# A change to a kernel

A Trainium2 kernel in raw Bass. Each change is traced through the code before it is run; then its result is given, and at the end why.

## The inputs

From the reference program:

~~~python
kernel_name = 'mk_vit_tower_d4_tok_img1024_r4_225faa'
~~~

The reference program's inputs, by name, type and shape:

~~~text
x: float32 [32, 3, 96, 96]
L0_tok_weight: float32 [256, 768]
L0_tok_class_token: float32 [1, 1, 256]
L0_tok_pos_embedding: float32 [1, 1, 256]
L0_attn_Wq: float32 [256, 256]
L0_attn_Wk: float32 [256, 256]
L0_attn_Wv: float32 [256, 256]
L0_attn_u: float32 [16, 16]
L0_attn_v: float32 [16, 16]
L0_attn_Wo: float32 [256, 256]
L0_attn_bo: float32 [256]
L0_ffn_w1: float32 [1024, 256]
L0_ffn_conv_w: float32 [1024, 1, 3]
L0_ffn_conv_b: float32 [1024]
L0_ffn_w2: float32 [256, 1024]
L1_attn_W1: float32 [256, 256]
L1_attn_b1: float32 [256]
L1_attn_W2: float32 [16, 256]
L1_attn_b2: float32 [16]
L1_attn_W3: float32 [16, 256]
L1_attn_b3: float32 [16]
L1_attn_A: float32 [256, 16]
L1_ffn_W1: float32 [4, 256, 1024]
L1_ffn_b1: float32 [4, 1024]
L1_ffn_W2: float32 [4, 1024, 256]
L1_ffn_b2: float32 [4, 256]
L1_ffn_Wu: float32 [256, 1]
L1_ffn_bu: float32 [1]
L2_attn_W_in: float32 [256, 1024]
L2_attn_conv_w: float32 [4, 1, 512]
L2_attn_conv_b: float32 [512]
L2_attn_W_x: float32 [512, 96]
L2_attn_W_dt: float32 [64, 512]
L2_attn_b_dt: float32 [512]
L2_attn_A_log: float32 [512, 16]
L2_attn_D: float32 [512]
L2_attn_W_out: float32 [512, 256]
L2_ffn_router_w: float32 [256, 16]
L2_ffn_gate_w: float32 [16, 256, 256]
L2_ffn_up_w: float32 [16, 256, 256]
L2_ffn_down_w: float32 [16, 256, 256]
L3_attn_w_ln1: float32 [256]
L3_attn_w_ln2: float32 [256]
L3_attn_W_qkvz: float32 [256, 3072]
L3_attn_W_ba: float32 [256, 16]
L3_attn_conv_w: float32 [2048, 4]
L3_attn_dt_bias: float32 [8]
L3_attn_A_log: float32 [8]
L3_attn_gate_norm_w: float32 [128]
L3_attn_W_out: float32 [1024, 256]
L3_attn_W_router: float32 [256, 8]
L3_attn_W_gate_e: float32 [8, 256, 128]
L3_attn_W_up_e: float32 [8, 256, 128]
L3_attn_W_down_e: float32 [8, 128, 256]
L3_ffn_w_ln1: float32 [256]
L3_ffn_Wq: float32 [256, 1024]
L3_ffn_Wkva: float32 [256, 64]
L3_ffn_Wkvb: float32 [32, 512]
L3_ffn_Wo: float32 [1024, 256]
L3_ffn_w_ln2: float32 [256]
L3_ffn_Wgate: float32 [256, 8]
L3_ffn_expert_bias: float32 [8]
L3_ffn_Wg: float32 [8, 256, 128]
L3_ffn_Wu: float32 [8, 256, 128]
L3_ffn_Wd: float32 [8, 128, 256]
L3_ffn_sWg: float32 [1, 256, 128]
L3_ffn_sWu: float32 [1, 256, 128]
L3_ffn_sWd: float32 [1, 128, 256]
~~~

## The kernel

This version passes the check below. Parts that the changes do not touch are left out, as marked.

~~~python
import math
from contextlib import ExitStack
import concourse.bass as bass
import numpy as np
from concourse import mybir
ALU = mybir.AluOpType
ACT = mybir.ActivationFunctionType
F32 = mybir.dt.float32
F32R = mybir.dt.float32r
BF16 = mybir.dt.bfloat16
U32 = mybir.dt.uint32
X = mybir.AxisListType.X
P = 128
B, S, D = 32, 37, 256
G = 3
TT = G * S
NT = 11
T = NT * TT
KC = D // P
NCH = 3
CH = T // NCH
BANK = 512
ROUND = 12582912.0
def sems(nc, stack, names):
    made = {n: nc.alloc_semaphore(n) for n in names.split()}
    for sem in made.values():
        nc.gpsimd.nop().then_inc(sem, 1)
    nc.all_engine_barrier()
    stack.callback(lambda: nc.clear_and_free_semaphores(list(made.values())))
    return made
def bufs(nc, stack):
    def sb(name, shape, dt=F32):
        return stack.enter_context(nc.sbuf_tensor(name, shape, dt))
# ... lines 34 to 36 left out
def chain(eng, sem, at=0):
# ... lines 38 to 44 left out
def flat2(ap):
    return ap.rearrange("p a d -> p (a d)")
def span(i, n):
    return slice(i * n, (i + 1) * n) if isinstance(i, int) else bass.ds(i * n if n > 1 else i, n)
def norm_transpose(nc, name, h, xT, ident, eps, center, w_dram=None, w_plus=0.0, x_tok=None, turn=True,
                   loads=()):
    with ExitStack() as stack:
        sb, ps = bufs(nc, stack)
# ... lines 53 to 138 left out
        def _(act):
# ... lines 140 to 152 left out
            for g, (a, b) in enumerate(groups):
                act.wait_ge(s["turned"], KC * g + 3)
                nc.scalar.activation(xT[:, 1, a * TT:b * TT], pt[:, NCH + g, 0:(b - a) * TT], ACT.Copy,
                                     scale=w[:, 1:2] if w_dram is not None else 1.0).then_inc(s["done"], 1)
def stage_tok(nc, d, h, ident):
    DIN = 768
    NK = DIN // P
    with ExitStack() as stack:
        sb, ps = bufs(nc, stack)
# ... lines 162 to 173 left out
        add = sb("tok_addend", [TT, NT, D])
# ... lines 175 to 200 left out
        def _(act):
# ... lines 202 to 211 left out
            def scaled(i):
                nc.scalar.activation(flat2(x[:, span(i, 1), :]), flat2(x[:, span(i, 1), :]), ACT.Copy,
                                     scale=r[:, span(i, 1)]).then_inc(s["tok_xr"], 1)
# ... lines 215 to 239 left out
        def _(pe):
# ... lines 241 to 244 left out
            def turn(i):
                pe.wait_ge(s["tok_q_ready"], i + 2)
                pe.wait_ge(s["tok_qT"], i + 1)
                one = flat2(qb[:, span(i, 1), :])
# ... lines 249 to 252 left out
            def product(i):
                pe.wait_ge(s["tok_qT"], i + 2)
                pe.wait_ge(s["tok_hdone"], i + 1)
                one = flat2(qT[:, span(i, 1), :])
# ... lines 257 to 266 left out
        def _(dve):
# ... lines 268 to 291 left out
            def rounded(i):
                dve.wait_ge(s["tok_xr"], i + 2)
                one = flat2(x[:, span(i, 1), :])
# ... lines 295 to 297 left out
            def add(i):
                dve.wait_ge(s["tok_mm"], i + 2)
                ht = flat2(h[:, span(i, 1), :])
                nc.vector.scalar_tensor_tensor(ht, po[0:TT, 0:D], inv[:, span(i, 1)], ht, ALU.mult, ALU.add
                                               ).then_inc(s["tok_hdone"], 1)
# ... lines 303 to 310 left out
def stage_attn0(nc, d, h, xT, ident):
    H, HG = 16, 8
    QG = 4
    NB = H // QG
    W = QG * S
    PG = (H + G - 1) // G
    with ExitStack() as stack:
        sb, ps = bufs(nc, stack)
# ... lines 319 to 357 left out
        def _(pe):
# ... lines 359 to 420 left out
            def project(i):
                pe.wait_ge(s["a_oT"], i + 2)
                for g in range(PG):
                    m = min(G, H - G * g) * 16
                    last = nc.tensor.matmul(psT[0:TT, 1, 0:D], oT[0:m, g, :], wo[0:m, g, :],
                                            start=(g == 0), stop=(g == PG - 1))
                last.then_inc(s["a_out_mm"], 1)
# ... lines 428 to 439 left out
        def _(act):
# ... lines 441 to 446 left out
            with act.Fori(0, NT) as i:
                act.wait_ge(s["a_max"], i + 2)
                act.wait_ge(s["a_turned"], i + 1)
                nc.scalar.activation(e[:, :, :], m1[:, :, :, :].rearrange("p b h j -> p (b h) j"), ACT.Exp,
                                     scale=0.25).then_inc(s["a_exp"], 1)
# ... lines 452 to 454 left out
                nc.scalar.activation(pT[:, 4, :], psT[0:TT, 1, 0:TT], ACT.Copy).then_inc(s["a_v2"], 1)
                nc.scalar.activation(pT[0:S, 5, :], psT[0:S, 1, TT:2 * TT], ACT.Copy).then_inc(s["a_v2"], 1)
# ... lines 457 to 461 left out
                nc.scalar.activation(oT[0:16, 5, :], psT[0:16, 1, TT:2 * TT], ACT.Copy).then_inc(s["a_oT"], 1)
# ... lines 463 to 486 left out
        def _(dve):
            dve.wait_ge(s["a_zero"], 2)
            n = 0
            for w in range(2):
                for c in range(KC):
                    for t in range(NCH):
                        dve.wait_ge(s["a_qk_mm"], n + 2)
                        src = psS[:, n % 4, 0:CH]
                        at = slice(t * CH, (t + 1) * CH)
# ... lines 496 to 504 left out
            def rotate(i):
# ... lines 506 to 511 left out
                for m in range(2):
                    at = bass.ds(i * TT + m, TT)
# ... lines 514 to 520 left out
            def softmax(i):
                dve.wait_ge(s["a_scores"], i + 2)
                dve.wait_ge(s["a_exp"], i + 1)
                part = [psS[0:TT, :, m * W:(m + 1) * W].rearrange("p b (h j) -> p b h j", j=S) for m in range(3)]
# ... lines 525 to 553 left out
            def add(i):
                dve.wait_ge(s["a_out_mm"], i + 2)
                link(nc.vector.tensor_tensor(tmp[:, :], psT[0:TT, 1, 0:D], bo[:, :], ALU.add))
                ht = h[:, i, :] if isinstance(i, int) else flat2(h[:, bass.ds(i, 1), :])
                nc.vector.tensor_tensor(ht, ht, tmp[:, :], ALU.add).then_inc(s["a_hdone"], 1)
# ... lines 559 to 607 left out
def stage_ffn0(nc, d, h, xT, ident):
# ... lines 609 to 611 left out
    with ExitStack() as stack:
        sb, ps = bufs(nc, stack)
# ... lines 614 to 620 left out
        s = sems(nc, stack, "f_v f_v2 f_v3 f_ones f_wsum f_wtot f_wq f_xq f_turned f_qT f_diag f_bc_mm f_bc "
# ... lines 622 to 636 left out
        bc = sb("f_bcb", [P, T])
# ... lines 638 to 651 left out
        def _(act):
# ... lines 653 to 664 left out
            def first_tap(c, u):
                act.wait_ge(s["f_hp"], 3 * c + 4)
                act.wait_ge(s["f_silu"], c)
                nc.scalar.activation(acc[u][:, :, :], hp[u][:, :, 0:S], ACT.Identity, scale=flat2(cw[:, span(c, 1), 0:1]),
                                     bias=cb[:, span(c, 1)]).then_inc(s["f_conv1"], 1)
# ... lines 670 to 741 left out
        def _(dve):
# ... lines 743 to 789 left out
            def largest(c):
                dve.wait_ge(s["f_silu"], c + 2)
                dve.wait_ge(s["f_amax"], c + 1)
                one = flat2(act1[:, span(c, 1), :])
                link2(nc.vector.scalar_tensor_tensor(amax[:, :], one, -1.0, amax[:, :], ALU.mult, ALU.max))
                nc.vector.tensor_tensor(amax[:, :], one, amax[:, :], ALU.max).then_inc(s["f_amax"], 1)
# ... lines 796 to 822 left out
            for g, (a, b) in enumerate(groups):
                nc.vector.tensor_copy(bc[:, a * TT:b * TT], pm[:, g, 0:(b - a) * TT]).then_inc(s["f_bc2"], 1)
            def add(g):
                for n in range(*groups[g]):
                    dve.wait_ge(s["f_out_mm"], n + 2)
                    nc.vector.scalar_tensor_tensor(h[:, n, :], pm[0:TT, n % NCH, 0:D], inv[:, n:n + 1], h[:, n, :],
                                                   ALU.mult, ALU.add).then_inc(s["f_hdone"], 1)
            for g, (a, b) in enumerate(groups):
                part = act1[:, :, a * TT:b * TT]
# ... lines 832 to 852 left out
def projected(nc, name, xT, layer, dst):
    w, bias, n = layer
    with ExitStack() as stack:
        _, ps = bufs(nc, stack)
        s = sems(nc, stack, f"{name}_mm {name}_done")
# ... lines 858 to 882 left out
def stage_gate1(nc, d, h, xT, ident):
    N = 16
    W = D + 2 * N
    with ExitStack() as stack:
        sb, ps = bufs(nc, stack)
# ... lines 888 to 892 left out
        s = sems(nc, stack, "g_v g_abs g_exp g_ln")
# ... lines 894 to 896 left out
        bc = sb("g_bc", [TT, NT, N])
# ... lines 898 to 900 left out
        def _(act):
            nc.scalar.activation(e[:, :, :], pre[:, :, 0:D], ACT.Abs).then_inc(s["g_abs"], 1)
            act.wait_ge(s["g_abs"], 2)
            nc.scalar.activation(e[:, :, :], e[:, :, :], ACT.Exp, scale=-1.0).then_inc(s["g_exp"], 1)
# ... lines 905 to 921 left out
def split_x(nc, name, xT, xh, xl):
    with ExitStack() as stack:
        s = sems(nc, stack, f"{name}_high {name}_low")
        block = stack.enter_context(nc.Block())
        @block.scalar
        def _(act):
            for k in range(KC):
                nc.scalar.activation(xh[:, k, :], xT[:, k, :], ACT.Copy).then_inc(s[f"{name}_high"], 1)
# ... lines 930 to 938 left out
def experts(nc, name, w_dram, w0, gates, xh, xl, h, E, U, FC, gated, up_bias=None):
    I = FC * P
    NU = 2 if gated else 1
    UPW = NU * KC * I
# ... lines 943 to 947 left out
    LAG = 1 if FC > 2 else 2
    RB = min(2, (U + 1) // 2)
    with ExitStack() as stack:
        sb, ps = bufs(nc, stack)
# ... lines 952 to 954 left out
        made = sems(nc, stack, " ".join(f"{name}_{k}" for k in names))
# ... lines 956 to 959 left out
        HW = (LAG + 1) * 4 * TT if LAG == 1 else T
# ... lines 961 to 971 left out
        units = [(u, g) for u in range(U) for g in range(3)]
# ... lines 973 to 982 left out
        def slot(t, u, g):
            bank, half = divmod(t - GROUPS[g][0], 2)
            return po[0:TT, (u * 3 + g) % 2 * 2 + bank, half * D:(half + 1) * D]
# ... lines 986 to 1009 left out
        def _(pe):
            def up(i, u, g):
                lo, hi = GROUPS[g]
                N = (hi - lo) * TT
# ... lines 1014 to 1018 left out
                for f in range(FC):
                    n = g * FC + f
                    pe.wait_ge(s["prod"], e * UP + n + 1)
                    for m in range(NU):
                        dst = pu[:, (n + u * UP) % 2, m, 0:N]
                        for k in range(KC):
                            at = (m * KC + k) * I + f * P
# ... lines 1026 to 1031 left out
            def down(i, u, g):
# ... lines 1033 to 1035 left out
                for t in range(lo, hi):
# ... lines 1037 to 1043 left out
                    for f in range(FC):
                        at = UPW + f * D
# ... lines 1046 to 1071 left out
        def _(act):
            def weights(i, u):
# ... lines 1074 to 1076 left out
                nc.scalar.activation(wh[u][:, :], w[r][:, :], ACT.Copy).then_inc(s[f"wh{r}"], 1)
            def main(i, u, n):
                g, f = divmod(n, FC)
                lo, hi = GROUPS[g]
                N = (hi - lo) * TT
# ... lines 1082 to 1085 left out
                if gated:
                    nc.scalar.activation(sg[:, n % NS, 0:N], src, ACT.Silu).then_inc(s["act"], 1)
# ... lines 1088 to 1090 left out
            def high(i, u, n):
# ... lines 1092 to 1095 left out
                at = hid_at(u, g)
# ... lines 1097 to 1117 left out
        def _(dve):
# ... lines 1119 to 1125 left out
            def add(i, u, g):
                lo, hi = GROUPS[g]
                e = i * U + u
                dve.wait_ge(s["acc"], e * NT + hi)
                for t in range(lo, hi):
                    if (t - lo) % 2 == 0:
                        dve.wait_ge(s["down_mm"], e * NT + min(t + 2, hi) + 1)
                    nc.vector.scalar_tensor_tensor(h[:, t, :], slot(t, u, g), flat2(gates[:, t:t + 1, span(e, 1)]),
                                                   h[:, t, :], ALU.mult, ALU.add).then_inc(s["acc"], 1)
                if g == 2:
                    nc.vector.nop().then_inc(s[f"used{u}"], 1)
            def unit(i, u, g, before):
                lo, hi = GROUPS[g]
                N = (hi - lo) * TT
                for f in range(FC):
                    n = g * FC + f
                    m = (i * U + u) * UP + n
                    if gated:
                        dve.wait_ge(s["act"], m + 2)
                        nc.vector.tensor_tensor(sg[:, n % NS, 0:N], sg[:, n % NS, 0:N],
                                                pu[:, (n + u * UP) % 2, 1, 0:N], ALU.mult).then_inc(s["prod"], 1)
# ... lines 1147 to 1149 left out
                    at = slice(hid_at(u, g), hid_at(u, g) + N)
# ... lines 1151 to 1154 left out
            def turn(i):
                for j, (u, g) in enumerate(units):
                    nxt = ahead(units, i, j, LAG)
# ... lines 1158 to 1164 left out
            if L:
                with dve.Fori(0, L) as i:
                    turn(i)
            turn(L)
def stage_ffn1(nc, d, h, xT, ident):
    E = 4
    with ExitStack() as stack:
        sb, ps = bufs(nc, stack)
# ... lines 1173 to 1180 left out
        with ExitStack() as inner:
            sb2, _ = bufs(nc, inner)
            s = sems(nc, inner, "e_u e_v")
# ... lines 1184 to 1217 left out
    b2 = np.zeros((4, P, D), np.float32)
    b2[:, 0] = i["L1_ffn_b2"]
    o["e_w"] = np.concatenate([up_cols(i["L1_ffn_W1"]), up_cols(i["L1_ffn_W2"]), b2], 2)
    o["e_b1"] = i["L1_ffn_b1"].reshape(4 * 8, P).T
def up_cols(w):
    e, k, n = w.shape
    return w.reshape(e, k // P, P, n).transpose(0, 2, 1, 3).reshape(e, P, -1)
def stage_scan(nc, d, h, xT, ident):
    DI, R, N, K = 512, 64, 16, 4
    C = DI // P
    SP = S + K - 1
    NB = (B + 1) // NCH
    W = C * CH
    with ExitStack() as stack:
        sb, ps = bufs(nc, stack)
        xc = sb("s_xc", [P, NCH, C, CH])
        res = sb("s_res", [P, NCH, C, CH])
# ... lines 1235 to 1247 stand in the diff
            norm_transpose(nc, "sn", h, xT, ident, 1e-5, True, loads=[
                (w_in[:, :, :], d["s_w_in"]), (w_x[:, :, :], d["s_w_x"]), (w_dt[:, :], d["s_w_dt"]),
                (cw[:, :, :], d["s_cw"]), (cb[:, :], d["s_cb"]), (b_dt[:, :], d["s_b_dt"]),
                (a[:, :, :], d["s_a"]), (dd[:, :], d["s_d"])])
            s = sems(nc, inner, "s_edge s_u s_log s_px_mm s_x s_tap0 s_taps s_xc_done s_res_done s_dbl_mm s_dbl s_dt_mm "
                                "s_dt s_e s_ln s_v s_a_exp s_bc_out s_dve")
            xp = [sb2(f"s_xp{n}", [P, B + 1, SP]) for n in range(2)]
            acc = [sb2(f"s_acc{n}", [P, B + 1, S]) for n in range(2)]
            e = sb2("s_eb", [P, NCH, C, CH])
            ln = sb2("s_lnb", [P, NCH, C, CH])
            pp = ps2("s_pp", [P, 6, BANK])
            block = inner.enter_context(nc.Block())
            @block.sync
            def _(sp):
                sp.wait_ge(s["s_dbl"], NCH + 1)
                for t in range(NCH):
                    for m in range(2):
                        sp.dma_start(bc_dram[t, :, m, :], xdbl[R + m * N:R + (m + 1) * N, t * CH:(t + 1) * CH]
# ... lines 1266 to 1268 left out
            def _(pe):
# ... lines 1270 to 1280 left out
                for t in range(NCH):
                    for c in range(C):
                        last = nc.tensor.matmul(pp[0:R + 2 * N, t, 0:CH], w_x[:, c, :], xc[:, t, c, :],
                                                start=(c == 0), stop=(c == C - 1))
                    last.then_inc(s["s_dbl_mm"], 1)
                for n in range(C * NCH):
# ... lines 1287 to 1290 left out
                    nc.tensor.matmul(pp[:, 3 + n % 3, 0:CH], w_dt[:, c * P:(c + 1) * P], xdbl[0:R, t * CH:(t + 1) * CH],
                                     start=True, stop=True).then_inc(s["s_dt_mm"], 1)
            @block.scalar
            def _(act):
                nc.scalar.activation(a[:, :, :], a[:, :, :], ACT.Exp).then_inc(s["s_a_exp"], 1)
                def first_tap(c):
# ... lines 1297 to 1299 left out
                    nc.scalar.activation(acc[c % 2][:, :, :], xp[c % 2][:, :, 0:S], ACT.Identity, scale=cw[:, c, 0:1],
                                         bias=cb[:, c:c + 1]).then_inc(s["s_tap0"], 1)
                first_tap(0)
                for c in range(C):
# ... lines 1304 to 1306 left out
                    nc.scalar.activation(xc[:, :, c, :], acc[c % 2][:, :, :].rearrange("p (t b) j -> p t (b j)", t=NCH),
                                         ACT.Silu).then_inc(s["s_xc_done"], 1)
                for n in range(C * NCH):
                    c, t = divmod(n, NCH)
                    act.wait_ge(s["s_px_mm"], C * NCH + n + 2)
                    nc.scalar.activation(res[:, t, c, :], pp[:, (C * NCH + n) % 6, 0:CH], ACT.Silu
                                         ).then_inc(s["s_res_done"], 1)
                for t in range(NCH):
                    act.wait_ge(s["s_dbl_mm"], t + 2)
                    nc.scalar.activation(xdbl[:, t * CH:(t + 1) * CH], pp[0:R + 2 * N, t, 0:CH], ACT.Copy
                                         ).then_inc(s["s_dbl"], 1)
                for t in range(NCH):
                    act.wait_ge(s["s_dt"], C * (t + 1) + 1)
                    nc.scalar.activation(e[:, t, :, :], delta[:, t, :, :], ACT.Abs).then_inc(s["s_e"], 1)
                for t in range(NCH):
                    act.wait_ge(s["s_e"], NCH + t + 1)
                    nc.scalar.activation(e[:, t, :, :], e[:, t, :, :], ACT.Exp, scale=-1.0).then_inc(s["s_e"], 1)
# ... lines 1324 to 1326 left out
            def _(pool):
                for n in range(2):
                    nc.gpsimd.memset(xp[n][:, :, :], 0.0).then_inc(s["s_edge"], 1)
                for t in range(NCH):
                    pool.wait_ge(s["s_u"], t + 2)
                    lf, ef = (flat2(x[:, t, :, :]) for x in (ln, e))
                    nc.gpsimd.tensor_tensor(lf, lf, ef, ALU.subtract).then_inc(s["s_log"], 1)
            @block.vector
            def _(dve):
# ... lines 1336 to 1363 left out
                for n in range(C * NCH):
                    t, c = divmod(n, C)
                    dve.wait_ge(s["s_dt_mm"], n + 2)
                    nc.vector.tensor_scalar(delta[:, t, c, :], pp[:, 3 + n % 3, 0:CH], b_dt[:, c:c + 1], None, ALU.add
                                            ).then_inc(s["s_dt"], 1)
                tmp = flat2(acc[0][:, :, :])
                def corrected(t):
                    dve.wait_ge(s["s_ln"], t + 2)
                    for c in range(C):
                        one, ef = tmp[:, c % 3 * CH:(c % 3 + 1) * CH], e[:, t, c, :]
                        link(nc.vector.tensor_scalar(one, ef, 1.0, None, ALU.add))
                        last = nc.vector.scalar_tensor_tensor(ef, one, -1.0, ef, ALU.add, ALU.subtract)
                    last.then_inc(s["s_u"], 1)
                    dve.wait_ge(s["s_u"], t + 2)
                def softplus(t):
                    dve.wait_ge(s["s_log"], t + 2)
                    df, lf = flat2(delta[:, t, :, :]), flat2(ln[:, t, :, :])
                    link(nc.vector.scalar_tensor_tensor(df, df, 0.0, lf, ALU.max, ALU.add))
                for t in range(NCH):
                    corrected(t)
                    if t:
                        softplus(t - 1)
# ... lines 1386 to 1524 stand in the diff
    o["s_w_dt"] = i["L2_attn_W_dt"]
    o["s_cw"] = i["L2_attn_conv_w"].reshape(4, 4, P).transpose(2, 1, 0)
    o["s_cb"] = i["L2_attn_conv_b"].reshape(4, P).T
    o["s_b_dt"] = i["L2_attn_b_dt"].reshape(4, P).T
    o["s_a"] = i["L2_attn_A_log"].reshape(4, P, 16).transpose(1, 2, 0)
    o["s_d"] = i["L2_attn_D"].reshape(4, P).T
    o["s_w_out"] = cols(i["L2_attn_W_out"], 4)
def router(sb, name, w_dram, bias_dram, iota_dram, E):
    layer, loads = linear(sb, name, w_dram, E, bias_dram)
    iota = sb(f"{name}_iota", [TT, E])
    return layer, iota, loads + [(iota[:, :], iota_dram)]
def top2_gates(nc, name, logits, gates, iota, ident, E, capacity=None):
    with ExitStack() as stack:
        sb, ps = bufs(nc, stack)
        made = sems(nc, stack, " ".join(f"{name}_{k}" for k in "v max exp hot turned cum back m8 idx".split()))
        s = {k[len(name) + 1:]: x for k, x in made.items()}
# ... lines 1541 to 1548 left out
        one = sb(f"{name}_one", [2 * E, T])
        pt = ps(f"{name}_pt", [P, NCH, BANK])
        pb = ps(f"{name}_pb", [P, BANK])
        block = stack.enter_context(nc.Block())
        @block.scalar
        def _(act):
            act.wait_ge(s["max"], 2)
            nc.scalar.activation(p[:, :, :], p[:, :, :], ACT.Exp).then_inc(s["exp"], 1)
        @block.tensor
        def _(pe):
            if capacity is not None:
                pe.wait_ge(s["hot"], 2)
                for g, (a, b) in enumerate(GROUPS):
# ... lines 1562 to 1571 left out
        def _(dve):
            link = chain(dve, s["v"])
            wide = [TT, NT, E]
            link(nc.vector.tensor_reduce(mx[:, :], logits[:, :, :], X, ALU.max))
            nc.vector.tensor_tensor(p[:, :, :], logits[:, :, :], mx[:, :].unsqueeze(2).broadcast_to(wide),
# ... lines 1577 to 1580 left out
            link(nc.vector.tensor_tensor(p[:, :, :], p[:, :, :], mx[:, :].unsqueeze(2).broadcast_to(wide), ALU.mult))
# ... lines 1582 to 1590 left out
            for k in range(2):
                last = nc.vector.tensor_tensor(hot[:, :, k, :], pick[:, :, k:k + 1].broadcast_to(wide),
                                               iota[:, :].unsqueeze(1).broadcast_to(wide), ALU.is_equal)
            if capacity is None:
                link(last)
                link(nc.vector.tensor_tensor(mx[:, :].unsqueeze(2), m8[:, :, 0:1], m8[:, :, 1:2], ALU.add))
                link(nc.vector.reciprocal(mx[:, :], mx[:, :]))
                link(nc.vector.tensor_tensor(pick[:, :, :], m8[:, :, 0:2],
                                             mx[:, :].unsqueeze(2).broadcast_to([TT, NT, 2]), ALU.mult))
                w = pick
            else:
                last.then_inc(s["hot"], 1)
                link(nc.vector.memset(one[:, :], 1.0))
# ... lines 1604 to 1620 left out
def stage_moe2(nc, d, h, xT, ident):
    E = 16
    capacity = max(1, math.ceil(B * S * 2 / E * 1.25))
    with ExitStack() as stack:
        sb, _ = bufs(nc, stack)
# ... lines 1626 to 1640 left out
def stage_delta(nc, d, h, xT, ident):
    HK, HV, DK, K = 4, 8, 128, 4
# ... lines 1643 to 1646 left out
    with ExitStack() as stack:
        sb, ps = bufs(nc, stack)
# ... lines 1649 to 1658 left out
        with ExitStack() as inner:
            sb2, ps2 = bufs(nc, inner)
            s = sems(nc, inner, "dc_in dc_edge dc_v dc_v2 dc_beta dc_e dc_ln dc_al "
# ... lines 1662 to 1695 left out
            def _(act):
                act.wait_ge(s["dc_in"], 33)
                nc.scalar.activation(al[:, :], al[:, :], ACT.Exp).then_inc(s["dc_al"], 1)
                nc.scalar.activation(e[:, :, :], ba[:, :, HV:], ACT.Abs).then_inc(s["dc_e"], 1)
                act.wait_ge(s["dc_e"], 2)
                nc.scalar.activation(e[:, :, :], e[:, :, :], ACT.Exp, scale=-1.0).then_inc(s["dc_e"], 1)
# ... lines 1702 to 1705 left out
                def first_tap(i, u):
# ... lines 1707 to 1713 left out
                    nc.scalar.activation(acc[u][:, :, :], xp[u][:, :, 0:S], ACT.Copy,
                                         scale=flat2(cw[:, span(2 * i + u, 1), 0:1])).then_inc(v[f"dc_tap{u}"], 1)
# ... lines 1716 to 1753 left out
        with ExitStack() as inner:
            sb2, ps2 = bufs(nc, inner)
            s = sems(nc, inner, "dl_in dl_sq dl_sum dl_ss dl_root dl_r dl_bc_mm dl_bc dl_v")
# ... lines 1757 to 1770 left out
            def _(act):
                for c in range(8):
                    nc.scalar.activation(sq[:, c, :], mix[:, c, :], ACT.Square).then_inc(s["dl_sq"], 1)
                for t in range(NCH):
                    at = slice(t * CH, (t + 1) * CH)
                    act.wait_ge(s["dl_ss"], t + 2)
                    nc.scalar.activation(root[:, at], ss[:, at], ACT.Sqrt).then_inc(s["dl_root"], 1)
# ... lines 1778 to 1795 left out
            def _(dve):
# ... lines 1797 to 1801 left out
                def inverse_root(t):
                    at = slice(t * CH, (t + 1) * CH)
# ... lines 1804 to 1808 left out
                    nc.vector.tensor_tensor(r[:, at], r[:, at], root[:, at], ALU.mult).then_inc(s["dl_r"], 1)
                def scale(t):
                    for c in range(8):
                        n = 8 * t + c
                        dve.wait_ge(s["dl_bc_mm"], n + 2)
                        at = mix[:, c, t * CH:(t + 1) * CH]
                        nc.vector.tensor_tensor(at, at, pb[:, n % 4, 0:CH], ALU.mult).then_inc(s["dl_bc"], 1)
# ... lines 1816 to 1820 left out
        with ExitStack() as inner:
            sb2, ps2 = bufs(nc, inner)
            s = sems(nc, inner, "da_in da_gm da_ks da_dec_mm da_kk_mm da_exp da_kept da_v da_out da_p")
# ... lines 1824 to 1831 left out
            wide = [TT, HV, TT]
            @block.sync
            def _(sp):
                sp.dma_start(m[:, :, :], d["d_masks"]).then_inc(s["da_in"], 16)
                with sp.Fori(0, NT) as i:
                    sp.wait_ge(s["da_kept"], i + 2)
                    for q in range(G):
                        at = slice(q * S, (q + 1) * S)
# ... lines 1840 to 1875 left out
            def _(act):
                with act.Fori(0, NT) as i:
# ... lines 1878 to 1881 left out
                    for n in (1, 0):
                        act.wait_ge(s["da_p" if n == 0 else "da_kept"], i + 1)
                        nc.scalar.activation(ex[:, n, :, :].rearrange("p (o h) x -> p o (h x)", o=2),
                                             pd[0:TT, 2 * n:2 * n + 2, 0:W2], ACT.Exp).then_inc(s["da_exp"], 1)
            @block.vector
            def _(dve):
                dve.wait_ge(s["da_in"], 17)
                V = 4
                with dve.Fori(0, NT) as i:
# ... lines 1891 to 1898 left out
                    one = ex[:, 1, :, :].rearrange("p (c r) x -> p c r x", r=2)
# ... lines 1900 to 1912 left out
        with ExitStack() as inner:
            sb2, ps2 = bufs(nc, inner)
            s = sems(nc, inner, "di_in di_zero di_v di_out")
            NG = B * HV // P
# ... lines 1917 to 1934 left out
            def _(dve):
# ... lines 1936 to 1939 left out
                for i in range(1, S):
                    half = i // 2 if i >= 16 else 0
                    blocks = [(0, half or i, 0), (half, i, half)][:2 if half else 1]
                    at, ones = 0, []
                    for lo, hi, j in blocks:
                        n = NG * (hi - lo) * (i - j)
                        one = pr[:, at:at + n].rearrange("p (g c j) -> p g c j", g=NG, c=hi - lo)
# ... lines 1947 to 1956 left out
        with ExitStack() as inner:
            sb2, ps2 = bufs(nc, inner)
            s = sems(nc, inner, "do_in do_zero do_t do_vs do_ps do_xs do_v_mm do_vb do_u_mm do_u do_o_mm do_z_mm "
# ... lines 1960 to 1977 left out
            wide = [TT, HV, DK]
# ... lines 1979 to 1981 left out
            def _(sp):
# ... lines 1983 to 1986 left out
                with sp.Fori(0, NT) as i:
                    sp.wait_ge(s["do_u_mm"], i + 1)
                    for q in range(G):
                        at = slice(q * S, (q + 1) * S)
# ... lines 1991 to 1993 left out
            def _(pool):
                nc.gpsimd.memset(tm[:, :, :], 0.0).then_inc(s["do_zero"], 1)
                pool.wait_ge(s["do_half"], 2)
                def stage_v(i):
                    pool.wait_ge(s["do_v_mm"], i + 1)
                    nc.gpsimd.tensor_copy(vs[:, :, :], mix[:, 2 * HK:CV, span(i, TT)]).then_inc(s["do_vs"], 1)
                def stage_x(i):
                    pool.wait_ge(s["do_z_mm"], i + 1)
                    nc.gpsimd.tensor_copy(xs[:, :, :], xT[:, :, span(i, TT)]).then_inc(s["do_xs"], 1)
# ... lines 2003 to 2019 left out
            def _(pe):
# ... lines 2021 to 2044 left out
                def outputs(i):
                    pe.wait_ge(s["do_u"], i + 2)
                    pe.wait_ge(s["do_ps"], i + 2)
                    pe.wait_ge(s["do_core"], i + 1)
                    for c in range(HV):
                        last = nc.tensor.matmul(po[0:TT, c // 4, (c % 4) * DK:(c % 4 + 1) * DK], pm[:, c, :],
                                                ub[:, c, :], start=True, stop=True)
                    last.then_inc(s["do_o_mm"], 1)
# ... lines 2053 to 2059 left out
                def project(i, ahead):
                    pe.wait_ge(s["do_c"], i + 2)
                    pe.wait_ge(s["do_z"], i + ahead + 2)
                    for c in range(HV):
                        last = nc.tensor.matmul(pz[0:TT, 0, 0:D], cT[:, c, :], wo[:, c, :], start=(c == 0),
                                                stop=(c == HV - 1))
                    last.then_inc(s["do_out_mm"], 1)
# ... lines 2067 to 2080 left out
            def _(act):
# ... lines 2082 to 2085 left out
                def copy_u(i):
                    act.wait_ge(s["do_u_mm"], i + 2)
                    act.wait_ge(s["do_o_mm"], i + 1)
                    nc.scalar.activation(ub[:, :, :], heads(pu), ACT.Copy).then_inc(s["do_u"], 1)
# ... lines 2090 to 2133 left out
                def add(i):
                    dve.wait_ge(s["do_out_mm"], i + 2)
                    ht = flat2(h[:, span(i, 1), :])
                    nc.vector.tensor_tensor(ht, ht, pz[0:TT, 0, 0:D], ALU.add).then_inc(s["do_h"], 1)
# ... lines 2138 to 2150 left out
def stage_moe3(nc, d, h, xT, ident):
    with ExitStack() as stack:
        sb, ps = bufs(nc, stack)
        E = 8
# ... lines 2155 to 2164 left out
def layout_delta(i, o):
# ... lines 2166 to 2177 left out
    scale = np.where(np.arange(8) < 4, P ** -0.5, 1.0)
# ... lines 2179 to 2187 left out
def stage_mla(nc, d, h, xT, ident):
    H, HD, NOPE = 16, 64, 32
    C = H * HD // P
    with ExitStack() as stack:
        sb, ps = bufs(nc, stack)
# ... lines 2193 to 2196 left out
        with ExitStack() as inner:
            sb2, ps2 = bufs(nc, inner)
# ... lines 2199 to 2206 left out
            s = sems(nc, inner, "lp_mm lp_raw lp_sw_mm lp_rot lp_v lp_k_mm lp_k lp_done")
# ... lines 2208 to 2244 left out
            def _(act):
                for n, (_, m, _, _) in enumerate(jobs):
# ... lines 2247 to 2249 left out
                    nc.scalar.activation(raw[n % 2][0:m, :].rearrange("p (t n) -> p t n", t=NCH), pp[0:m, :, 0:CH],
                                         ACT.Copy).then_inc(s["lp_raw"], 1)
                for c in range(C):
                    act.wait_ge(s["lp_k_mm"], c + 2)
                    nc.scalar.activation(kT[:, c, :].rearrange("p (t n) -> p t n", t=NCH),
                                         (pp, pw)[c % 2][:, :, 0:CH], ACT.Copy).then_inc(s["lp_k"], 1)
            @block.vector
            def _(dve):
                link = chain(dve, s["lp_v"])
                for n, (_, m, _, dst) in enumerate(jobs):
                    one = dst if n else dst[:, :]
# ... lines 2261 to 2271 left out
                    nc.vector.tensor_tensor(one, one, sw[0:m, :], ALU.add).then_inc(s["lp_rot"], 1)
                    dve.wait_ge(s["lp_rot"], n + 2)
        with ExitStack() as inner:
            sb2, ps2 = bufs(nc, inner)
            s = sems(nc, inner, "la_in la_zero la_qs la_kx la_lat la_s_mm la_sc la_max la_exp la_sum la_turned la_pT "
# ... lines 2277 to 2304 left out
            def _(pool):
                nc.gpsimd.memset(kx[:, :, :, :], 0.0).then_inc(s["la_zero"], 1)
                with pool.Fori(0, NT) as i:
                    pool.wait_ge(s["la_s_mm"], i + 1)
                    nc.gpsimd.tensor_copy(qs[:, :, :], q[:, :, bass.ds(i * TT, TT)]).then_inc(s["la_qs"], 1)
# ... lines 2310 to 2312 left out
            def _(act):
                act.wait_ge(s["la_zero"], 2)
                def keys(i):
                    act.wait_ge(s["la_s_mm"], i + 1)
                    for n in range(2):
                        at = slice(n * HD, (n + 1) * HD)
# ... lines 2319 to 2361 left out
            def _(pe):
# ... lines 2363 to 2413 left out
                def project(i):
                    pe.wait_ge(s["la_oT"], i + 2)
                    for n in range(NQ):
                        last = nc.tensor.matmul(psT[0:TT, 1, 0:D], oT[:, n, :], wo[:, n, :], start=(n == 0),
                                                stop=(n == NQ - 1))
                    last.then_inc(s["la_out_mm"], 1)
# ... lines 2420 to 2439 left out
            def _(dve):
# ... lines 2441 to 2452 left out
                def add(i):
                    dve.wait_ge(s["la_out_mm"], i + 2)
                    ht = flat2(h[:, span(i, 1), :])
                    nc.vector.tensor_tensor(ht, ht, psT[0:TT, 1, 0:D], ALU.add).then_inc(s["la_h"], 1)
                def scale(i):
# ... lines 2458 to 2485 left out
def stage_moe4(nc, d, h, xT, ident):
    with ExitStack() as stack:
        sb, ps = bufs(nc, stack)
        E = 8
# ... lines 2490 to 2495 left out
        one = sb("l_one", [TT, NT, 1])
# ... lines 2497 to 2565 left out
    add = np.zeros((B + 1, S, D), f)
# ... lines 2567 to 2575 left out
        sb, _ = bufs(nc, stack)
        h = sb("h", [TT, NT, D])
        xT = sb("xT", [P, KC, T + 1])
        ident = sb("ident", [P, P])
# ... lines 2580 to 2622 left out
~~~

## The check

Each version is built for the chip and then run in the instruction-level simulator with its race detector on. The run must end, and the outputs must be finite and agree with the reference within bounds. A version can fail by a data race, a semaphore race, a deadlock, NaN or inf, wrong values, a read of memory that it has not written, or a refusal by the build. The simulator fills memory that was never written with NaN and refuses most reads of bytes that still belong to an earlier tile. The race detector takes semaphore waits and drains, with what follows from them, as order. Queue order serves between TensorE's matmuls and transposes, except in the row-tile case below; on another engine it does not order a compute instruction's write after an earlier compute instruction's read, whatever the distance. It also counts as data races, when nothing orders them, two engines on one PSUM bank and 32-partition quadrant, reads included; two matmuls from different row tiles of one tiling mode into one bank and quadrant; and two Pool instructions in which different Q7 cores both read or both write the same 16 partitions, the cores being counted from each operand's start partition. A wait on an engine's compute instruction covers its earlier compute instructions. Most reads of SBUF or PSUM bytes last written under another tensor's name are refused, padding included.

## Change 1, to the kernel above

~~~diff
--- before.py
+++ after.py
@@ -1235,13 +1235,13 @@
         delta = sb("s_delta", [P, NCH, C, CH])
         a = sb("s_a", [P, N, C])
         dd = sb("s_d", [P, C])
-        xdbl = sb("s_xdbl", [R + 2 * N, T])
         bc_dram = nc.dram_tensor("s_bc", (NCH, N, 2, CH), F32, kind="Internal").ap()
         with ExitStack() as inner:
             sb2, ps2 = bufs(nc, inner)
             w_in = sb2("s_w_in", [P, KC, 2 * DI])
             w_x = sb2("s_w_x", [P, C, R + 2 * N])
             w_dt = sb2("s_w_dt", [R, DI])
+            xdbl = sb2("s_xdbl", [R + 2 * N, T])
             cw = sb2("s_cw", [P, C, K])
             cb = sb2("s_cb", [P, C])
             b_dt = sb2("s_b_dt", [P, C])
@@ -1386,139 +1386,171 @@
                 softplus(NCH - 1)
         with ExitStack() as inner:
             sb2, ps2 = bufs(nc, inner)
-            NBC = 4
-            s = sems(nc, inner, "c_du c_exp c_start c_zero c_y_mm c_y c_ym c_w c_out_mm c_out " +
-                     " ".join(f"c_da{u} c_dbu{u} c_scan{u} c_yt{u} c_sum{u}" for u in range(2)) +
-                     "".join(f" c_bc{b}" for b in range(NBC)))
-            v = s
+            HC, YB, DB = 2, 6, 4
+            HW = HC * CH
+            units = [(t, c) for t in range(NCH) for c in range(0, C, HC)]
+            K2 = len(units) * N
+            on_pool = [n % 8 in (2, 5, 7) for n in range(N)]
+            at = [(u, n) for u in range(len(units)) for n in range(N)]
+            pooled = [0]
+            for _, n in at:
+                pooled.append(pooled[-1] + on_pool[n])
+            s = sems(nc, inner, "c_du c_dg c_w c_zero c_exp c_da c_dbu c_scan c_vec c_pool c_sum c_ym c_out_mm c_out "
+                     + " ".join(f"c_bc{n}" for n in range(N)))
             du = sb2("c_dub", [P, NCH, C, CH])
-            bc = [sb2(f"c_bcb{b}", [P, 2, CH]) for b in range(NBC)]
-            da = [sb2(f"c_dab{u}", [P, W]) for u in range(2)]
-            dbu = [sb2(f"c_dbub{b}", [P, W]) for b in range(NBC)]
-            st = [sb2(f"c_st{u}", [P, W]) for u in range(2)]
-            zero = sb2("c_zerob", [P, CH], BF16)
+            bc = [sb2(f"c_bcb{n}", [P, 2, CH]) for n in range(N)]
+            dbu = [sb2(f"c_dbub{b}", [P, HW]) for b in range(DB)]
+            st = [sb2(f"c_st{b}", [P, HW]) for b in range(YB)]
+            dg = sb2("c_dgb", [P, C, P])
+            zero = sb2("c_zerob", [P, HW // S])
             w_out = sb2("c_w_out", [P, C, D])
             ycol = sb2("c_ycol", [P, C, T])
-            pc = ps2("c_pc", [P, C, BANK])
+            da = [ps2(f"c_da{u}", [P, 2 * BANK]) for u in range(2)]
+            pc = ps2("c_pc", [P, HC, BANK])
             po = ps2("c_po", [P, 2, BANK])
             block = inner.enter_context(nc.Block())
             done = [(t * CH) // TT for t in range(NCH + 1)]
             def slot(t, n):
                 bank, half = divmod(n - done[t], 2)
                 return po[0:TT, bank, half * D:(half + 1) * D]
+            def wide(ap):
+                return ap.rearrange("p (c n) -> p c n", c=HC)
             @block.sync
             def _(sp):
+                def load(t, n):
+                    sp.dma_start(bc[n][:, :, :].rearrange("p m n -> p (m n)"),
+                                 bc_dram[t, n:n + 1].rearrange("a m n -> a (m n)").broadcast_to([P, 2 * CH])
+                                 ).then_inc(s[f"c_bc{n}"], 16)
+                for n in range(4):
+                    load(0, n)
                 sp.dma_start(w_out[:, :, :], d["s_w_out"]).then_inc(s["c_w"], 16)
-                def load(t, i, b):
-                    sp.dma_start(bc[b][:, :, :].rearrange("p m n -> p (m n)"),
-                                 bc_dram[t, span(NBC * i + b, 1)].rearrange("a m n -> a (m n)")
-                                 .broadcast_to([P, 2 * CH])).then_inc(s[f"c_bc{b}"], 16)
-                for b in range(NBC):
-                    load(0, 0, b)
-                for t in range(NCH):
-                    with sp.Fori(0 if t else 1, N // NBC) as i:
-                        for b in range(NBC):
-                            m = t * 8 + 2 * i + b // 2
-                            sp.wait_ge(s[f"c_dbu{b % 2}"], m)
-                            sp.wait_ge(s[f"c_yt{b % 2}"], m)
-                            load(t, i, b)
+                for n in range(4, N):
+                    load(0, n)
+                for t in range(1, NCH):
+                    for n in range(N):
+                        k = (2 * t - 1) * N + n
+                        sp.wait_ge(s["c_dbu"], k + 2)
+                        if on_pool[n]:
+                            sp.wait_ge(s["c_pool"], pooled[k + 1] + 1)
+                        else:
+                            sp.wait_ge(s["c_vec"], k + 2)
+                        load(t, n)
             @block.scalar
             def _(act):
                 act.wait_ge(s["c_zero"], 2)
-                for t in range(NCH):
-                    with act.Fori(0, N // 2) as i:
-                        for u in range(2):
-                            act.wait_ge(v[f"c_scan{u}"], t * 8 + i + 1)
-                            for c in range(C):
-                                last = nc.scalar.activation(da[u][:, c * CH:(c + 1) * CH], delta[:, t, c, :], ACT.Exp,
-                                                            scale=flat2(a[:, bass.ds(2 * i + u, 1), c:c + 1]))
-                            last.then_inc(s["c_exp"], 1)
-                            act.wait_ge(s["c_exp"], t * 16 + 2 * i + u + 2)
-                            nc.scalar.activation(da[u][:, :].rearrange("p (b j) -> p b j", j=S)[:, :, 0:1],
-                                                 zero[:, 0:W // S].unsqueeze(2), ACT.Copy).then_inc(v[f"c_da{u}"], 1)
+                for k, (u, n) in enumerate(at):
+                    t, c0 = units[u]
+                    if k >= 2:
+                        act.wait_ge(s["c_vec"], k)
+                    for c in range(HC):
+                        last = nc.scalar.activation(da[k % 2][:, c * CH:(c + 1) * CH], delta[:, t, c0 + c, :], ACT.Exp,
+                                                    scale=a[:, n, c0 + c:c0 + c + 1])
+                    last.then_inc(s["c_exp"], 1)
+                    act.wait_ge(s["c_exp"], k + 2)
+                    nc.scalar.activation(da[k % 2][:, 0:HW].rearrange("p (b j) -> p b j", j=S)[:, :, 0:1],
+                                         zero[:, :].unsqueeze(2), ACT.Copy).then_inc(s["c_da"], 1)
             @block.gpsimd
             def _(pool):
-                pool.wait_ge(s["c_du"], 2)
-                def inputs(t, i, b):
-                    pool.wait_ge(s[f"c_bc{b}"], (t * (N // NBC) + i) * 16 + 17)
-                    nc.gpsimd.tensor_tensor(dbu[b][:, :].rearrange("p (c n) -> p c n", c=C), du[:, t, :, :],
-                                            bc[b][:, 0:1, :].broadcast_to([P, C, CH]), ALU.mult
-                                            ).then_inc(s[f"c_dbu{b % 2}"], 1)
-                for b in range(NBC):
-                    inputs(0, 0, b)
-                for t in range(NCH):
+                def inputs(k):
+                    u, n = at[k]
+                    t, c0 = units[u]
                     pool.wait_ge(s["c_du"], t + 2)
-                    with pool.Fori(0 if t else 1, N // NBC) as i:
-                        for b in range(NBC):
-                            pool.wait_ge(s[f"c_scan{b % 2}"], t * 8 + 2 * i + b // 2)
-                            inputs(t, i, b)
+                    pool.wait_ge(s[f"c_bc{n}"], t * 16 + 17)
+                    if k >= DB:
+                        pool.wait_ge(s["c_vec"], k - DB + 2)
+                    nc.gpsimd.tensor_tensor(wide(dbu[k % DB][:, :]), du[:, t, c0:c0 + HC, :],
+                                            bc[n][:, 0:1, :].broadcast_to([P, HC, CH]), ALU.mult
+                                            ).then_inc(s["c_dbu"], 1)
+                def outputs(k):
+                    n = at[k][1]
+                    pool.wait_ge(s["c_vec"], k + 2)
+                    one = wide(st[k % YB][:, :])
+                    nc.gpsimd.tensor_tensor(one, one, bc[n][:, 1:2, :].broadcast_to([P, HC, CH]), ALU.mult
+                                            ).then_inc(s["c_pool"], 1)
+                for k in range(DB - 1):
+                    inputs(k)
+                for k, (u, n) in enumerate(at):
+                    if k + DB - 1 < K2:
+                        inputs(k + DB - 1)
+                    if on_pool[n]:
+                        outputs(k)
             @block.tensor
             def _(pe):
-                def project(t):
-                    pe.wait_ge(s["c_ym"], t + 2)
-                    pe.wait_ge(s["c_out"], done[t] + 1)
-                    for n in range(done[t], done[t + 1]):
-                        for c in range(C):
-                            last = nc.tensor.matmul(slot(t, n), ycol[:, c, n * TT:(n + 1) * TT], w_out[:, c, :],
-                                                    start=(c == 0), stop=(c == C - 1))
+                def project(t, n):
+                    pe.wait_ge(s["c_ym"], 2 * t + 3)
+                    if t:
+                        pe.wait_ge(s["c_out"], done[t] + 1)
+                    for c in range(C):
+                        last = nc.tensor.matmul(slot(t, n), ycol[:, c, n * TT:(n + 1) * TT], w_out[:, c, :],
+                                                start=(c == 0), stop=(c == C - 1))
                     last.then_inc(s["c_out_mm"], 1)
-                pe.wait_ge(s["c_zero"], 2)
-                pe.wait_ge(s["c_w"], 17)
-                for t in range(NCH):
-                    if t:
-                        project(t - 1)
-                    for c in range(C):
-                        nc.tensor.matmul(pc[:, c, 0:CH], zero[:, 0:P], zero[:, :], start=True, stop=False,
+                pe.wait_ge(s["c_dg"], C + 1)
+                for u, (t, c0) in enumerate(units):
+                    pe.wait_ge(s["c_ym"], u + 1)
+                    for c in range(HC):
+                        nc.tensor.matmul(pc[:, c, 0:CH], dg[:, c0 + c, :], xc[:, t, c0 + c, :], start=True, stop=False,
                                          skip_group_check=True)
-                    with pe.Fori(0, N // 2) as i:
-                        for u in range(2):
-                            pe.wait_ge(v[f"c_yt{u}"], t * 8 + i + 2)
-                            for c in range(C):
-                                last = nc.tensor.matmul(pc[:, c, 0:CH], ident[:, :], st[u][:, c * CH:(c + 1) * CH],
-                                                        start=False, stop=False, skip_group_check=True)
-                            last.then_inc(v[f"c_sum{u}"], 1)
-                    for c in range(C):
-                        last = nc.tensor.matmul(pc[:, c, 0:CH], zero[:, 0:P], zero[:, :], start=False, stop=True,
-                                                skip_group_check=True)
-                    last.then_inc(s["c_y_mm"], 1)
-                project(NCH - 1)
+                    for n in range(N):
+                        k = u * N + n
+                        if on_pool[n]:
+                            pe.wait_ge(s["c_pool"], pooled[k + 1] + 1)
+                        else:
+                            pe.wait_ge(s["c_vec"], k + 2)
+                        for c in range(HC):
+                            last = nc.tensor.matmul(pc[:, c, 0:CH], ident[:, :], st[k % YB][:, c * CH:(c + 1) * CH],
+                                                    start=False, stop=(n == N - 1), skip_group_check=True)
+                        last.then_inc(s["c_sum"], 1)
+                        if t and c0 == 0 and 4 <= n < 4 + done[t] - done[t - 1]:
+                            if n == 4 and t == 1:
+                                pe.wait_ge(s["c_w"], 17)
+                            project(t - 1, done[t - 1] + n - 4)
+                for n in range(done[NCH - 1], NT):
+                    project(NCH - 1, n)
             @block.vector
             def _(dve):
-                def add(t):
-                    dve.wait_ge(s["c_out_mm"], t + 2)
-                    for n in range(done[t], done[t + 1]):
-                        nc.vector.tensor_tensor(h[:, n, :], h[:, n, :], slot(t, n), ALU.add).then_inc(s["c_out"], 1)
+                def add(n):
+                    t = max(x for x in range(NCH) if done[x] <= n)
+                    dve.wait_ge(s["c_out_mm"], min(n + 2 - (n - done[t]) % 2, done[t + 1]) + 1)
+                    nc.vector.tensor_tensor(h[:, n, :], h[:, n, :], slot(t, n), ALU.add).then_inc(s["c_out"], 1)
+                def evict(u):
+                    t, c0 = units[u]
+                    dve.wait_ge(s["c_sum"], (u + 1) * N + 1)
+                    nc.vector.tensor_tensor(ycol[:, c0:c0 + HC, t * CH:(t + 1) * CH], pc[:, :, 0:CH],
+                                            res[:, t, c0:c0 + HC, :], ALU.mult).then_inc(s["c_ym"], 1)
                 nc.vector.memset(zero[:, :], 0.0).then_inc(s["c_zero"], 1)
-                for t in range(NCH):
+                nc.vector.tensor_tensor(du[:, 0, :, :], delta[:, 0, :, :], xc[:, 0, :, :], ALU.mult
+                                        ).then_inc(s["c_du"], 1)
+                for c in range(C):
+                    nc.vector.tensor_scalar(dg[:, c, :], ident[:, :], dd[:, c:c + 1], None, ALU.mult
+                                            ).then_inc(s["c_dg"], 1)
+                for t in range(1, NCH):
                     nc.vector.tensor_tensor(du[:, t, :, :], delta[:, t, :, :], xc[:, t, :, :], ALU.mult
                                             ).then_inc(s["c_du"], 1)
-                for t in range(NCH):
-                    with dve.Fori(0, N // NBC) as i:
-                        for b in range(NBC):
-                            u = b % 2
-                            m = t * 8 + 2 * i + b // 2
-                            dve.wait_ge(v[f"c_da{u}"], m + 2)
-                            dve.wait_ge(v[f"c_dbu{u}"], m + 2)
-                            dve.wait_ge(v[f"c_sum{u}"], m + 1)
-                            nc.vector.tensor_tensor_scan(st[u][:, :], da[u][:, :], dbu[b][:, :], 0.0, ALU.mult, ALU.add
-                                                         ).then_inc(v[f"c_scan{u}"], 1)
-                            dve.wait_ge(v[f"c_scan{u}"], m + 2)
-                            dve.wait_ge(v[f"c_bc{b}"], (t * (N // NBC) + i) * 16 + 17)
-                            nc.vector.tensor_tensor(st[u][:, :].rearrange("p (c n) -> p c n", c=C),
-                                                    st[u][:, :].rearrange("p (c n) -> p c n", c=C),
-                                                    bc[b][:, 1:2, :].broadcast_to([P, C, CH]), ALU.mult
-                                                    ).then_inc(v[f"c_yt{u}"], 1)
-                    if t:
-                        add(t - 1)
-                    dve.wait_ge(s["c_y_mm"], t + 2)
-                    for c in range(C):
-                        last = nc.vector.scalar_tensor_tensor(ycol[:, c, t * CH:(t + 1) * CH], xc[:, t, c, :],
-                                                              dd[:, c:c + 1], pc[:, c, 0:CH], ALU.mult, ALU.add)
-                    last.then_inc(s["c_y"], 1)
-                    dve.wait_ge(s["c_y"], t + 2)
-                    part = ycol[:, :, t * CH:(t + 1) * CH]
-                    nc.vector.tensor_tensor(part, part, res[:, t, :, :], ALU.mult).then_inc(s["c_ym"], 1)
-                add(NCH - 1)
+                for k, (u, n) in enumerate(at):
+                    t, c0 = units[u]
+                    dve.wait_ge(s["c_da"], k + 2)
+                    dve.wait_ge(s["c_dbu"], k + 2)
+                    if k >= YB:
+                        dve.wait_ge(s["c_sum"], k - YB + 2)
+                    da_k = da[k % 2][:, 0:HW]
+                    if on_pool[n]:
+                        nc.vector.tensor_tensor_scan(st[k % YB][:, :], da_k, dbu[k % DB][:, :], 0.0, ALU.mult, ALU.add
+                                                     ).then_inc(s["c_vec"], 1)
+                    else:
+                        nc.vector.tensor_tensor_scan(da_k, da_k, dbu[k % DB][:, :], 0.0, ALU.mult, ALU.add
+                                                     ).then_inc(s["c_scan"], 1)
+                        dve.wait_ge(s["c_scan"], k - pooled[k] + 2)
+                        dve.wait_ge(s[f"c_bc{n}"], t * 16 + 17)
+                        nc.vector.tensor_tensor(wide(st[k % YB][:, :]), wide(da_k),
+                                                bc[n][:, 1:2, :].broadcast_to([P, HC, CH]), ALU.mult
+                                                ).then_inc(s["c_vec"], 1)
+                    if u and n == 2:
+                        evict(u - 1)
+                    if t and c0 == 0 and 8 <= n < 8 + done[t] - done[t - 1]:
+                        add(done[t - 1] + n - 8)
+                evict(len(units) - 1)
+                for n in range(done[NCH - 1], NT):
+                    add(n)
 def layout_scan(i, o):
     o["s_w_in"] = cols(i["L2_attn_W_in"], KC)
     o["s_w_x"] = cols(i["L2_attn_W_x"], 4)
~~~

### Trace

1. Hunks in order.
   - `xdbl` moves from the outer stack to the first inner stack.
   - The second inner block changes to `HC=2`, `HW=814`, 6 `units`, `K2=96`, `on_pool` for n = 2,5,7,10,13,15, and new semaphores.
   - SBUF: 16 `bc`, 4 `dbu`, 6 `st`, `dg`, `zero` in F32. PSUM: `da` x2, `pc`, `po`.
   - SP loops are unrolled. ACT writes PSUM `da`. Pool does inputs and some outputs. PE seeds with `dg` and interleaves `project`. DVE scans, multiplies, evicts and adds.

2. PSUM space: each `da` is 1024 fp32 = 2 banks, so 4 for two; `pc` 2, `po` 2. That makes 8 of 8, and no outer PSUM tensor is printed in this stage. It fits exactly.

3. SBUF bytes per partition.
   - Inner: `du` 19536, `bc` 16*3256 = 52096, `dbu` 13024, `st` 19536, `dg` 2048, `zero` 88, `w_out` 4096, `ycol` 19536. Sum 129960.
   - Outer: `xc`, `res`, `delta` 58608, `a` 256, `dd` 16. Sum 58880.
   - Global: `h` 11264, `xT` 2*1222*4 = 9776, `ident` 512. Sum 21552.
   - Total 210392 against about 208 KiB, so about 2400 remain. Rounding to 32 bytes costs 8 on each of 26 buffers and a little elsewhere, under 400. With `xdbl` (4884) still outside, the total would be 215276, over the limit, so the move is what makes it fit. Global lines from 2580 are left out; no further global tensor is printed.

4. Does anything read `xdbl` after the first inner block? Of the stage's own earlier tensors, the second block reads only `bc_dram`, `delta`, `xc`, `res`, `a`, `dd`. The writer and both readers of `xdbl` (ACT copy, SP DMA, PE matmul) sit in the first block. Closed.

5. ACT to DVE on `da`. `act.wait_ge(s["c_vec"], k)`: from 1, value k means vec 0..k-2 are complete.
   - k=2 waits for 2, vec(0) done, and then writes `da[0]`; k=95 waits for 95, vec(93).
   - Each k raises `c_vec` once: on the scan when pooled, else on the product, which covers the scan before it.
   - The zero Copy follows `c_exp >= k+2`, so its write over the Exp is ordered. `c_da` then reaches k+2, which DVE awaits.
   - ACT on `da[k%2]` and DVE on the other `da` are in disjoint bank pairs. No collision.

6. Are the operands legal? The second Exp writes columns 407..813, across the bank edge at 512; data are fp32. The one-bank limit on the PSUM page of the Trainium skill concerns a matmul output, and VectorE and ScalarE may write 4-byte dtypes. The scan takes `da_k` from PSUM and `dbu` from SBUF, one PSUM tensor input, as that page requires. The product and `evict` also have one. 814/37 = 22 matches `zero` [P,22]. The zero at each 37th element resets the recurrence, both before a batch row and at the second channel group's start (407 = 11*37). Pool touches only SBUF. Legal as printed.

7. Scan in place, then product: `c_scan` needs `k - pooled[k] + 2`.
   - k=0: 2. k=3: pooled[3]=1, so 4; scans 0, 1, 3 bring 1 to 4. k=94: pooled[94]=35, so 61; 59 earlier plus this one plus 1 = 61. Good.
   - In-place reads and writes advance element by element over identical addresses in one instruction.

8. `st` with YB=6. At k=6, DVE waits `c_sum >= 2`: sum(0) done. At k=95 it waits 91: sum(89).
   - Pool writes `st` in place only after `c_vec >= k+2`. PE waits `c_pool >= pooled[k+1]+1` (k=2: 2; k=95: 37), or `c_vec >= k+2`.
   - So DVE's rewrite is behind PE's read, and through it behind Pool.

9. `dbu` with DB=4: inputs(4) waits `c_vec >= 2`, vec(0) complete; inputs(95) waits 93, vec(91). DVE waits `c_dbu >= k+2`. `du` is guarded by `c_du >= t+2`, and DVE raises it in t order. Closed.

10. `bc`. load(1,0): k=16, waits `c_dbu >= 18` and `c_vec >= 18`. load(1,2): k=18, pooled[19]=7, so `c_pool >= 8`. load(2,15): k=63, pooled[64]=24, so 25.
    - k is the second unit of chunk t-1, the last user; earlier users are on the same engines.
    - Every consumer has passed its `c_bc{n}` wait before the next load is issued, so no wait can be met by a wrong increment. The per-n semaphore has one DMA in flight at a time.

11. PE sums. The seed `dg` gives out[m] = dd[m]*xc[m], matching the removed D term. `c_dg >= 5` covers all four. `start=True` covers columns 0..406 of each bank; c=0 and c=1 are in different banks, so neither clears the other's bits. Reuse waits `c_ym >= u+1`, which is evict(u-1). `evict` waits `(u+1)*16+1`, all 16 sums. `po` groups are in other banks. Result (D*x + sum)*res is unchanged.

12. `done` = [0,3,7,11]. project(0,0..2) runs at u=2, n=4..6; project(1,3..6) at u=4, n=4..7; then 7..10.
    - Wait `c_ym >= 2t+3`: t=0 needs 3, evicts 0 and 1; t=2 needs 7, all six.
    - Slice 3 spans columns 333..443, covered by evicts 0..3. evict(4), from column 814, does not meet columns up to 776.
    - `c_w` is awaited before the first project.

13. Could an add read a `po` bank while PE writes it? add(0) waits min(2,3)+1 = 3: projects 0 and 1, both halves. add(2) waits 4; add(3) waits 6, projects 3 and 4; add(7) waits 10; add(10) waits 12. A new chunk waits `c_out >= done[t]+1`, all earlier adds. Bank conflict closed.

14. Is there a cycle? DVE evicts u-1 after vec(16u+2), needing sum(16u-1). That needs outputs(16u-1), behind inputs(16u+2), which needs vec(16u-2): already done. Its `bc[2]` load needs only the preceding unit's n=2 work and smaller n. PE's seed waits for that evict, while DVE through n=2 needs sums only to 16u-4. At u=2, n=8, add(0) needs PE through n=5, which rests on outputs(5), inputs(8) and vec(4) of that unit. project at n=4 rests on the evict at n=2. No cycle. The tail runs project 7..10 after evict(5), then adds.

15. DVE in-queue write after read: `ycol`, `dg` and `du` regions are each written once; each `h` slice is touched once. `a` is sliced to [P,1] as a scale. No unordered pair appears. Loads after w_out in SP have no wait and target fresh buffers.

16. Weighing: no race, stale read or cycle was found. The riskiest new access is ACT rewriting `da[k%2]` in the PSUM bank pair DVE scanned in place, closed by `act.wait_ge(s["c_vec"], k)`. The remaining doubt is the SBUF margin of about 2.4 KiB. The forecast is a pass.

Verdict before the run: it passes the check (chance of passing: 85 in 100).

### Result

The version passed the check. It also gave the right result on a Trainium2 chip.

## Why change 1 passed

A near version failed with a data race:

~~~text
PsumBankConflict: PSUM bank conflict (core 0): DVE READ(c_po) and the earlier PE WRITE(c_po) both use PSUM bank 6, partitions 0-31, and nothing orders them: the earlier instruction is PE instruction #2969 and engine DVE is only synchronized with PE instructions through #2963.
Prior Instruction I-7092 :  PE Matmult out=[dt.float32@c_po_set+256:[[1024, 111], [1, 256]]] in=[dt.float32@c_w_out_set+768:[[1024, 128], [1, 256]], dt.float32@c_ycol_set+3774:[[4884, 128], [1, 111]]] start_tensor_calc=False stop_tensor_calc=True tile_size=(128, 128) tile_position=(0, 0)  update:S[c_out_mm]++1
[cut]
~~~

From that version to this one:

~~~diff
--- before.py
+++ after.py
@@ -1511,5 +1511,5 @@
                 def add(n):
                     t = max(x for x in range(NCH) if done[x] <= n)
-                    dve.wait_ge(s["c_out_mm"], n + 2)
+                    dve.wait_ge(s["c_out_mm"], min(n + 2 - (n - done[t]) % 2, done[t + 1]) + 1)
                     nc.vector.tensor_tensor(h[:, n, :], h[:, n, :], slot(t, n), ALU.add).then_inc(s["c_out"], 1)
                 def evict(u):
~~~

The easiest place to break is `c_po`, where `slot(t, n)` puts two projections into the halves of one PSUM bank. While DVE adds one half, PE may still be writing the other. The passing line is `dve.wait_ge(s["c_out_mm"], min(n + 2 - (n - done[t]) % 2, done[t + 1]) + 1)`. With `done` = 0, 3, 7, 11, add(0) waits for 3, so projections 0 and 1 are complete. add(2) waits for 4, as its bank has no partner; add(3) waits for 6 and add(10) for 12. Writes of a later chunk are held by `pe.wait_ge(s["c_out"], done[t] + 1)`.

The near version waited for `n + 2`. For add(0) that is 2, projection 0 alone. Its message names a PE write at `c_po` offset 256, the second half of the first bank, reading `c_ycol` at 3774 = 3*1221 + 111: the last matmul of projection 1. PE #2963 fits the end of projection 0; two sum matmuls and four of projection 1 lead to #2969. The message does not name the DVE read's slice; it is likely add(0).

The rule comes from the message and the PSUM page: two engines may not use one bank and quadrant unordered, even at disjoint columns. The other waits recount correctly, and this version passed the simulator and gave the right result on a chip.

The trace in hindsight. Step 13 decided it: it asks for both halves of each `po` bank, and its values 3, 4, 6, 10 and 12 recount correctly. Step 15 is false in "Loads after w_out in SP have no wait": that holds for the 12 loads of chunk 0 with n = 4 to 15, while the 32 loads of chunks 1 and 2 wait on `c_dbu` and on `c_pool` or `c_vec`, as step 10 itself shows. Step 3 guesses the 32-byte rounding and rests on left-out lines for further global tensors; step 2 likewise for outer PSUM tensors. The pass settles that both memories fit, leaving the exact margin unprinted. Step 16 ranks the `da` rewrite as riskiest, while the near version's run broke on `c_po`.

To carry over. When a per-chunk wait is split into per-slice waits and two slices share a PSUM bank, check that the reader waits for every matmul into that bank that is not itself held behind the read, with the odd last slice counted, and not only for its own half.
